# A change to a kernel

A Trainium2 kernel in raw Bass. Each change is traced through the code before it is run; then its result is given, and at the end why.

## The inputs

From the reference program:

~~~python
kernel_name = 'mk_prb_d1_jaxref_r8_6e9a6e'
~~~

The reference program's inputs, by name, type and shape:

~~~text
L0_attn_x: float32 [16, 256, 256]
L0_attn_wq: float32 [256, 256]
L0_attn_wk: float32 [256, 256]
L0_attn_wv: float32 [256, 256]
L0_attn_wo: float32 [256, 256]
L0_attn_fq1_w: float32 [16, 16]
L0_attn_fq1_b: float32 [16]
L0_attn_fq2_w: float32 [16, 16]
L0_attn_fq2_b: float32 [16]
L0_attn_fk1_w: float32 [16, 16]
L0_attn_fk1_b: float32 [16]
L0_attn_fk2_w: float32 [16, 16]
L0_attn_fk2_b: float32 [16]
L0_attn_norm_w: float32 [16]
L0_ffn_router_w: float32 [8, 256]
L0_ffn_gate_w: float32 [8, 512, 256]
L0_ffn_up_w: float32 [8, 512, 256]
L0_ffn_down_w: float32 [8, 256, 512]
~~~

## The kernel

This version passes the check below. Parts that the changes do not touch are left out, as marked.

~~~python
from contextlib import ExitStack
import concourse.bass as bass
from concourse import mybir
from concourse.alu_op_type import AluOpType as ALU
F32 = mybir.dt.float32
F32R = mybir.dt.float32r
BF16 = mybir.dt.bfloat16
I32 = mybir.dt.int32
U32 = mybir.dt.uint32
ACT = mybir.ActivationFunctionType
X_AXIS = mybir.AxisListType.X
P = 128
NT = 4096
D = 256
KC = D // P
BLK = 512
NBLK = NT // BLK
TT = BLK // P
DK = 16
HH = P // DK
PAIRS = HH // 2
NE = 8
# ... lines 23 to 32 left out
WE = KC * NI * 2 + IC * D
PIECES = 8
PW = WE // PIECES
NPAIR = 2 * PAIRS
NS = 8
# ... lines 38 to 46 stand in the diff
    def link(self, ins):
        ins.then_inc(self.sem, 1)
        self.n += 1
        self.eng.wait_ge(self.sem, self.n if self.base is None else self.base + self.n)
class TileCounts:
# ... lines 52 to 62 left out
    def step(self):
        self.eng.reg_mov(self.present, self.following)
def build(nc, x, wqk_nat, small, wvr, wo, wffn, out):
    ctx = ExitStack()
    with ctx:
        def sb(name, shape, dt=F32):
            return ctx.enter_context(nc.sbuf_tensor(name, shape, dt))
        def ps(name, shape, dt=F32):
            return ctx.enter_context(nc.psum_tensor(name, shape, dt))
        def sem(name):
            return ctx.enter_context(nc.semaphore(name))
        x_blk = x.rearrange("(s t p) d -> s p t d", t=TT, p=P)
# ... lines 75 to 79 left out
        head_mean = sb("head_mean", [P, P])
        causal = sb("causal", [P, P])
        before = sb("before", [P, P], BF16)
        ones_bf = sb("ones_bf", [P, P], BF16)
# ... lines 84 to 88 left out
        eps = sb("eps", [P, 1])
# ... lines 90 to 105 left out
        idx_acc = sb("idx_acc", [P, NE, 2, NT // P])
# ... lines 107 to 113 left out
        xa = sb1("xa", [P, TT, D])
# ... lines 115 to 120 left out
        ln_o = sb1("ln_o", [P, 2, BLK])
# ... lines 122 to 132 left out
        qz = sb1("qz", [P, 2, 2, BLK])
# ... lines 134 to 136 left out
        s_sb = sb1("s_sb", [P, NS, 4, P])
        sq = sb1("sq", [P, 2, BLK])
        rstd_o = sb1("rstd_o", [P, 2, BLK])
        on = sb1("on", [P, 2, BLK])
        on_hi = sb1("on_hi", [P, 2, BLK], F32R)
        on_lo = sb1("on_lo", [P, 2, BLK], F32R)
        xr = sb1("xr", [P, TT, D])
        yout = sb1("yout", [P, TT, D])
# ... lines 145 to 155 left out
        slot = sb1("slot", [P, TT, NE])
        slot_lo = sb1("slot_lo", [P, TT * NE, 2], BF16)
        slot_hi = sb1("slot_hi", [P, TT * NE, 2], BF16)
        oh_lo = sb1("oh_lo", [P, TT * NE, P], BF16)
# ... lines 160 to 171 left out
        gT_lo = sb2("gT_lo", [P, KC, FT], F32R)
        sg = sb2("sg", [P, IC, FT])
        h = sb2("h", [P, IC, FT])
        h_hi = sb2("h_hi", [P, IC, FT], F32R)
        h_lo = sb2("h_lo", [P, IC, FT], F32R)
# ... lines 177 to 195 stand in the diff
                 "ls_ok ex_ok sel_ok rank_ps rank_ok slot_ok lo_ok oh_ok idx_ps idx_ok w_ok table_in wtab_in "
                 "dve_step pool_step tab_ok w_in wsplit "
# ... lines 198 to 215 left out
        def _(sp):
            sp.dma_start(xa[:, :, :], x_blk[0]).then_inc(x_in, DMA)
            sp.dma_start(smalls[:, :], small).then_inc(small_in, DMA)
            sp.dma_start(nat, wqk_nat).then_inc(natural, DMA)
            sp.dma_start(wvr_raw, wvr).then_inc(vo_in, DMA)
            sp.dma_start(wo_raw, wo).then_inc(vo_in, DMA)
            sp.wait_ge(split_ok, 2)
            for piece in range(PIECES):
                cols = slice(piece * PW, (piece + 1) * PW)
                sp.dma_start(w_raw[:, cols], wffn[0][:, cols]).then_inc(w_in, DMA)
            def tokens_out(s):
                sp.dma_start(table_blk[s][:, :, 0:D], xna[:, :, :]).then_inc(table_in, DMA)
# ... lines 228 to 257 stand in the diff
            sp.dma_start(out_blk[NBLK - 1], yout[:, :, :]).then_inc(yout_free, DMA)
            for e in range(1, NE + 1):
                next_weights(e)
        @block.gpsimd
        def _(pool):
# ... lines 263 to 265 left out
            g.memset(causal[:, :], 1.0).then_inc(pool_step, 1)
            g.memset(before[:, :], 1.0).then_inc(pool_step, 1)
# ... lines 268 to 283 left out
            g.tensor_scalar(head_mean[:, :], head_mask[:, :, :].rearrange("p h d -> p (h d)"), 1.0 / DK, None,
                            ALU.mult).then_inc(masks, 1)
# ... lines 286 to 296 left out
            g.memset(yout[:, 0, 0:1], 0.0).then_inc(yout_free, DMA)
# ... lines 298 to 308 left out
            def add_rows():
                for sub, landed in enumerate((scattered_a, scattered_b)):
                    pool.indirect_dma_start(
                        out=out, out_offset=bass.IndirectOffsetOnAxis(ap=s_idx[:, sub:sub + 1], axis=0),
                        in_=ybuf[:, sub, :], in_offset=None, compute_op=ALU.add).then_inc(landed, DMA)
# ... lines 314 to 332 left out
            step = pool.alloc_register("pool_steps")
            pool.reg_mov(step, 13)
            def link(ins):
                ins.then_inc(pool_step, 1)
                pool.wait_ge(pool_step, pool.snap(step) + 1)
# ... lines 338 to 359 left out
            def scatter():
# ... lines 361 to 367 left out
                for sub, (scaled, landed) in enumerate(((ya_ok, scattered_a), (yd_ok, scattered_b))):
                    pool.wait_ge(scaled, n)
                    pool.sem_inc(pool_gate, 1)
                    pool.indirect_dma_start(
                        out=out, out_offset=bass.IndirectOffsetOnAxis(ap=s_idx[:, sub:sub + 1], axis=0),
                        in_=ybuf[:, sub, :], in_offset=None, compute_op=ALU.add).then_inc(landed, DMA)
# ... lines 374 to 405 left out
        def _(act):
            a = nc.scalar
            a.preload_act_table_set("natural_log_exp_and_others")
            def token_rstd(s):
                act.wait_ge(var_ok, s + 1)
                a.activation(ln_x[:, :], var_eps[:, :], ACT.Ln).then_inc(ln_x_ok, 1)
                act.wait_ge(ln_x_ok, s + 1)
# ... lines 413 to 419 stand in the diff
                act.wait_ge(on_ok, 2 * s + half + 1)
                a.activation(on_hi[:, half, :], on[:, half, :], ACT.Copy).then_inc(onhi_ok, 1)
            def front(s, banks=xt_banks):
                for c in range(KC):
                    act.wait_ge(xt_ps, KC * s + c + 1)
                    a.activation(xT_hi[:, c, :], banks[c][:, :], ACT.Copy).then_inc(xhi_ok, 1)
            def one_hot_tokens(s):
                act.wait_ge(slot_ok, s + 1)
                a.activation(oh_rhs[:, :, 0, :], oh_hi[:, :, :], ACT.Copy, scale=part[:, 0:1])
                for t in range(TT):
                    e = slice(t * NE, (t + 1) * NE)
# ... lines 431 to 437 stand in the diff
                act.wait_ge(xstat_ok, s + 1)
                if not first:
                    act.wait_ge(table_in, DMA * s)
                    act.wait_ge(xt_ps, KC * s)
                for t in range(TT):
                    last = a.activation(xna[:, t, :], xa[:, t, :], ACT.Identity, bias=nmr_x[:, t:t + 1],
                                        scale=rstd_x[:, t:t + 1])
                last.then_inc(xn_ok, 1)
            def queries_masked(s, half):
                act.wait_ge(qk_ok, 4 * s + half + 2)
                for par in range(2):
# ... lines 449 to 455 stand in the diff
                a.activation(w_hi[par][:, bass.ds(c0, PW)], w_raw[:, bass.ds(c0, PW)], ACT.Copy).then_inc(whi_ok, 1)
            def values_out(s, t):
                act.wait_ge(v_ps, TT * s + (1, 3, 2, 4)[t])
                a.activation(vz[:, t, :, 0:4:3, :], values_banks[t][:, 0:D].rearrange("p (g e d) -> p g e d", e=2, d=DK),
                             ACT.Copy).then_inc(v_ok, 1)
            def keys_by_token(s, half):
                act.wait_ge(kt_ps, 2 * s + half + 1)
                a.activation(k_tok[:, half, :, :].rearrange("p b m -> p (b m)"), kt_banks[half][:, 0:2 * P],
                             ACT.Copy).then_inc(kt_ok, 1)
# ... lines 465 to 506 stand in the diff
                f, bank = fused_order[i]
                act.wait_ge(fused_ps, i + 1)
                a.activation(wqk_hi[:, f, :, :].rearrange("p c n -> p (c n)"), bank[:, :], ACT.Copy).then_inc(setup_act, 1)
            fused_hi(0)
            fused_hi(1)
            front(0, S)
            fused_hi(2)
            fused_hi(3)
            act.wait_ge(setup_dve, 1)
# ... lines 516 to 536 stand in the diff
            act.reg_mov(done, 0)
            wcol = act.alloc_register("act_weight_col")
            act.reg_mov(wcol, 0)
            def tokens_hi(n):
                a.activation(gT_hi[:, :, :].rearrange("p c t -> p (c t)"), A[0][:, :], ACT.Copy).then_inc(ghi_ok, 1)
            def token_weights(n):
                act.wait_ge(xg_free, n + 2)
                a.activation(w_tok[:, bass.ds(n * (SUB * NE), SUB * NE)].rearrange("p (a e) -> p a e", a=SUB),
                             xg[:, :, D:AUG], ACT.Copy).then_inc(wt_ok, 1)
            def outputs_a(t):
# ... lines 547 to 550 left out
                a.activation(ybuf[:, 0, :], O[0][:, 0:D], ACT.Copy, scale=w_tok[:, bass.ds(c, 1)]).then_inc(ya_ok, 1)
# ... lines 552 to 587 left out
        def _(dve):
# ... lines 589 to 591 left out
            def norm_stats(s, chain):
                dve.wait_ge(x_in, DMA * s + DMA)
                for t in range(TT):
                    last = v.bn_stats(stats[:, t, :], xa[:, t, :])
                chain.link(last)
                dve.sem_inc(dve_gate, 1)
                for t in range(TT):
                    last = v.bn_aggr(mv[:, t, :], stats[:, t, :])
                chain.link(last)
                v.tensor_scalar(var_eps[:, :], mv[:, :, 1], LN_EPS, None, ALU.add).then_inc(var_ok, 1)
            def norm_refine(s, chain):
                dve.wait_ge(rs0_ok, s + 1)
                chain.link(v.tensor_tensor(newton[:, :], rstd_x[:, :], rstd_x[:, :], ALU.mult))
                chain.link(v.tensor_tensor(newton[:, :], newton[:, :], var_eps[:, :], ALU.mult))
                chain.link(v.tensor_scalar(newton[:, :], newton[:, :], -0.5, 1.5, ALU.mult, ALU.add))
                chain.link(v.tensor_tensor(rstd_x[:, :], rstd_x[:, :], newton[:, :], ALU.mult))
                v.scalar_tensor_tensor(nmr_x[:, :], mv[:, :, 0], -1.0, rstd_x[:, :], ALU.mult, ALU.mult).then_inc(xstat_ok, 1)
            def tokens_low(s, c, banks=xt_banks):
                dve.wait_ge(xhi_ok, KC * s + c + 1)
                v.tensor_tensor(xT_lo[:, c, :], banks[c][:, :], xT_hi[:, c, :].bitcast(F32), ALU.subtract).then_inc(xlo_ok, 1)
            def logits_out(s, half):
                dve.wait_ge(v_ok, TT * s + 2 * half + 2)
                v.tensor_copy(lg[:, half, :], values_banks[half][:, D:AUG])
# ... lines 615 to 631 stand in the diff
                v.tensor_tensor(ls[:, :, :], lg[:, :, :], mx[:, :].unsqueeze(2).to_broadcast([P, TT, NE]),
                                ALU.subtract).then_inc(ls_ok, 1)
            def softmax_tail(s, chain):
                dve.wait_ge(ex_ok, s + 1)
                chain.link(v.tensor_reduce(sm[:, :], ex[:, :, :], axis=X_AXIS, op=ALU.add))
                chain.link(v.reciprocal(sm[:, :], sm[:, :]))
                chain.link(v.tensor_tensor(pr[:, :, :], ex[:, :, :], sm[:, :].unsqueeze(2).to_broadcast([P, TT, NE]),
                                           ALU.mult))
            def choose(s, step, chain, first=False):
# ... lines 641 to 649 left out
                if step == 2:
                    chain.link(v.tensor_tensor(c_gt[:, :, :, :], c_gt[:, :, :, :], pf, ALU.mult))
                    chain.link(v.tensor_reduce(cum[:, :, :], c_gt[:, :, :, :], axis=X_AXIS, op=ALU.add))
                    chain.link(v.tensor_scalar(keep[:, :, :], cum[:, :, :], TOP_P, None, ALU.is_le))
                    v.tensor_copy(sel[:, :, :], keep[:, :, :]).then_inc(sel_ok, 1)
# ... lines 655 to 667 stand in the diff
                chain.link(v.tensor_tensor(keep[:, :, :], keep[:, :, :],
                                           from_end[:, :].unsqueeze(2).to_broadcast([P, TT, NE]), ALU.mult))
                dve.wait_ge(rank_ok, s + 1)
                chain.link(v.tensor_tensor(slot[:, :, :], slot[:, :, :], keep[:, :, :], ALU.add))
# ... lines 672 to 685 left out
            def one_hot(s, part):
                n = TT * NE // 2
                ins = one_hot_rows(oh_lo, lo_iota, slot_lo, slice(part * n, part * n + n))
                if part == 1:
                    ins.then_inc(lo_ok, 1)
# ... lines 691 to 694 left out
            def head_norm(s, half, chain):
                dve.wait_ge(ro_ok, 2 * s + half + 1)
                v.tensor_tensor(on[:, half, :], O[half][:, :], rstd_o[:, half, :], ALU.mult).then_inc(on_ok, 1)
            def state(s, half):
                dve.wait_ge(kv_ps, 2 * s + half + 1)
# ... lines 700 to 716 stand in the diff
                dve.wait_ge(whi_ok, piece + 1)
# ... lines 718 to 773 stand in the diff
            dve.wait_ge(masks, 1)
            for f, bank in fused_order:
                v.tensor_tensor(feat[:, f, :].rearrange("p (h d) -> p h d", h=HH), head_mask[:, :, :],
                                smalls[:, f * DK:(f + 1) * DK].unsqueeze(1).to_broadcast([P, HH, DK]),
                                ALU.mult).then_inc(feat_ok, 1)
# ... lines 779 to 782 left out
            v.tensor_scalar(bq2[:, :], smalls[:, 4 * DK + 1:4 * DK + 2], DK ** -0.5, None,
                            ALU.mult).then_inc(setup_dve, 1)
            def fused_lo(i):
                f, bank = fused_order[i]
                dve.wait_ge(setup_act, i + 1)
                v.tensor_tensor(wqk_lo[:, f, :, :].rearrange("p c n -> p (c n)"), bank[:, :],
                                wqk_hi[:, f, :, :].rearrange("p c n -> p (c n)").bitcast(F32),
                                ALU.subtract).then_inc(fused_ok, 1)
# ... lines 791 to 805 left out
            v.memset(mx[:, :], 0.0).then_inc(y_ok, 2)
            v.memset(sm[:, :], 0.0).then_inc(idx_ok, 1)
# ... lines 808 to 830 stand in the diff
            v.tensor_copy(idx_all[:, 0:NE * (NT // P)], idx_f[:, :, :].rearrange("p e n -> p (e n)")).then_inc(tab_ok, 1)
# ... lines 832 to 835 left out
            v.memset(h[:, :, 0:1], 0.0).then_inc(h_free, IC)
# ... lines 837 to 846 stand in the diff
            dve.reg_mov(wcol, 0)
            def tokens_lo(n):
                dve.wait_ge(ghi_ok, n + 1)
                v.tensor_tensor(gT_lo[:, :, :].rearrange("p c t -> p (c t)"), A[0][:, :],
                                gT_hi[:, :, :].rearrange("p c t -> p (c t)").bitcast(F32), ALU.subtract).then_inc(glo_ok, 1)
            def outputs_b(t):
# ... lines 853 to 856 left out
                v.tensor_scalar(ybuf[:, 1, :], O[1][:, 0:D], w_tok[:, bass.ds(c + NE, 1)], None, ALU.mult).then_inc(yd_ok, 1)
# ... lines 858 to 862 left out
            def tile(e, quarter=None):
# ... lines 864 to 868 left out
                for ic in range(IC):
                    dve.wait_ge(silu_ok, t * IC + (ic + 1))
                    v.tensor_tensor(h[:, ic, :], sg[:, ic, :], bank_gu(ic)[:, FT:2 * FT], ALU.mult).then_inc(h_free, 1)
# ... lines 872 to 892 left out
        def _(pe):
            mm = nc.tensor.matmul
            def product(out_ap, l_hi, l_lo, r_hi, r_lo, n, k):
                mm(out_ap, l_hi, r_hi, start=(k == 0), stop=False)
                mm(out_ap, l_hi, r_lo, start=False, stop=False)
                return mm(out_ap, l_lo, r_hi, start=False, stop=(k == n - 1))
            def transposes(s, c, banks=xt_banks):
                pe.wait_ge(xn_ok, s + 1)
                for t in range(TT):
                    last = nc.tensor.transpose(banks[c][:, t * P:(t + 1) * P], xna[:, t, c * P:(c + 1) * P], ident[:, :])
                last.then_inc(xt_ps, 1)
            def project(bank, f, half):
                w = slice(half * P, (half + 1) * P)
                for c in range(KC):
                    last = product(bank[:, :], wqk_hi[:, f, c, w], wqk_lo[:, f, c, w], xT_hi[:, c, :], xT_lo[:, c, :], KC, c)
                return last
            def values_logits(s, t):
                tok = slice(t * P, (t + 1) * P)
                for c in range(KC):
# ... lines 912 to 941 stand in the diff
                    for b in range(2):
# ... lines 943 to 949 stand in the diff
                        w = vz[:, t, half * PAIRS + g, 2 * par:2 * par + 2, :].rearrange("p a d -> p (a d)")
                        last = mm(O[half][32 * g:32 * g + 32, t * P:(t + 1) * P], w, s_sb[:, (PAIRS * quad + g) % NS, n, :],
                                  start=(chunk == 0 and n == 0), stop=True, skip_group_check=True, tile_position=(0, 32 * g))
# ... lines 953 to 974 stand in the diff
                pe.wait_ge(qk_ok, 4 * s + (1, 4)[half])
                for b in range(2):
                    tok = slice(2 * b * P, (2 * b + 1) * P)
                    o = nc.tensor.transpose(kt_banks[half][:, b * P:(b + 1) * P], k[:, half, tok], ident[:, :])
                o.then_inc(kt_ps, 1)
            def state(s, half):
                pe.wait_ge(kt_ok, 2 * s + half + 1)
                for b in range(2):
# ... lines 983 to 1057 stand in the diff
            pe.wait_ge(natural, DMA)
            for i, (f, bank) in enumerate(fused_order):
                pe.wait_ge(feat_ok, i + 1)
                for kc in range(KC):
# ... lines 1062 to 1065 left out
                if i == 1:
                    for c in range(KC):
                        transposes(0, c, S)
# ... lines 1069 to 1090 stand in the diff
            done = pe.alloc_register("pe_tiles")
            pe.reg_mov(done, 0)
# ... lines 1093 to 1100 left out
            pe.wait_ge(y_ok, 2 * NBLK + 2)
            def tile(ep, par, load_count=False):
# ... lines 1103 to 1117 left out
                for ic in range(IC):
                    pe.wait_ge(hlo_ok, t * IC + (ic + 1))
                    w = slice(down0 + ic * D, down0 + (ic + 1) * D)
                    for sub in range(SUB):
                        tok = slice(sub * P, (sub + 1) * P)
# ... lines 1123 to 1163 left out
~~~

## The check

Each version is built for the chip and then run in the instruction-level simulator with its race detector on. The run must end, and the outputs must be finite and agree with the reference within bounds. A version can fail by a data race, a semaphore race, a deadlock, NaN or inf, wrong values, a read of memory that it has not written, or a refusal by the build. The simulator fills memory that was never written with NaN and refuses most reads of bytes that still belong to an earlier tile.

## Change 1, to the kernel above

~~~diff
--- before.py
+++ after.py
@@ -38,9 +38,6 @@
 LAG = 2
 WARM = 12
 DMA = 16
-def pair(p):
-    g = p % 2 * 2
-    return p // 4, p // 2 % 2, (g, g + 1)
 class Chain:
     def __init__(self, eng, sem, base=None):
         self.eng, self.sem, self.base, self.n = eng, sem, base, 0
@@ -177,19 +174,25 @@
         w_tok = sb2("w_tok", [P, (NE * MAX_TILES + 1) * SUB * NE])
         w_hi.append(sb2("w_hi1", [P, WE], F32R))
         w_lo.append(sb2("w_lo1", [P, WE], F32R))
-        A = [ps(f"A{i}", [P, 512]) for i in range(4)]
+        ring = ps("ring", [P, 3, 512])
+        A = [ps("A0", [P, 512]), ps("A1", [P, 512]), ring[:, 1, :], ps("A3", [P, 512])]
         S_both = ps("S", [P, 2, 512])
         S = [S_both[:, i, :] for i in range(2)]
-        k_banks = [(A[0], A[2]), (A[3], A[0])]
-        q_banks = [(A[1], A[3]), (A[2], A[1])]
-        values_banks = [A[0], A[1], A[2], A[3]]
-        fused_order = [(2, k_banks[0][0]), (3, k_banks[0][1]), (0, q_banks[0][0]), (1, q_banks[0][1])]
-        kt_banks = [A[0], A[3]]
-        wo_banks = [A[2], A[1]]
-        rank_bank = idx_bank = A[0]
-        ms_bank = A[1]
-        xt_banks = [A[2], A[0]]
-        O = [ps(f"O{i}", [P, 512]) for i in range(2)]
+        O = [ring[:, 0, :], ring[:, 2, :]]
+        score_banks = [(S_both[:, :, :], ring[:, 0:2, :]), (S_both[:, :, :], ring[:, 0:3:2, :]),
+                       (S_both[:, :, :], ring[:, 1:3, :]), (S_both[:, :, :], ring[:, 1:3, :])]
+        ring_first = (1, 0, 0, 0)
+        k_banks = [(A[3], A[0]), (A[0], A[3])]
+        q_banks = [(A[1], A[2]), (A[1], A[2])]
+        values_banks = [A[0], A[1], A[3], A[3]]
+        kt_banks = [A[0], A[1]]
+        wo_banks = [A[3], A[0]]
+        last_wo_banks = [A[2], A[1]]
+        rank_bank, last_rank_bank = A[2], A[1]
+        idx_bank, last_idx_bank = A[1], A[3]
+        ms_banks = S
+        xt_banks = [A[3], A[0]]
+        fused_order = [(3, A[0]), (2, A[3]), (1, A[2]), (0, A[1])]
         names = ("small_in vo_in natural masks counts feat_ok fused_ps fused_ok split_ok setup_dve setup_act "
                  "x_in xn_ok xt_ps xhi_ok xlo_ok lg_ok proj_ps t2_ok qk_ok qz_ok xstat_ok v_ps v_ok kt_ps kt_ok kv_ps kv_ok "
                  "s_ps s_ok pv_ps sq_ok ms_ps ro_ok var_ok rs0_ok ln_x_ok ln_o_ok on_ok onhi_ok onlo_ok wo_ps xr_in yout_free y_ok "
@@ -228,30 +231,30 @@
             sp.wait_ge(xn_ok, 1)
             tokens_out(0)
             sp.dma_start(xa[:, :, :], x_blk[1]).then_inc(x_in, DMA)
-            def first_half(s, first, more, last=False):
+            def round_of(s, first, last, more):
                 if not first:
                     sp.wait_ge(y_ok, 2 * s)
                     sp.dma_start(xr[:, :, :], x_blk[s - 1]).then_inc(xr_in, DMA)
+                if not last:
+                    sp.wait_ge(xn_ok, s + 2)
+                    tokens_out(s + 1)
+                if more:
+                    sp.dma_start(xa[:, :, :], x_blk[s + 2]).then_inc(x_in, DMA)
                 sp.wait_ge(w_ok, s + 1)
                 sp.dma_start(table_blk[s][:, :, D:AUG], wgt[:, :, :]).then_inc(wtab_in, DMA)
                 if not first:
                     sp.wait_ge(y_ok, 2 * s + 2)
                     sp.dma_start(out_blk[s - 1], yout[:, :, :]).then_inc(yout_free, DMA)
-                if not last:
-                    sp.wait_ge(xn_ok, s + 2)
-                    tokens_out(s + 1)
-                if more:
-                    sp.dma_start(xa[:, :, :], x_blk[s + 2]).then_inc(x_in, DMA)
             def next_weights(e):
                 for piece in range(PIECES):
                     cols = slice(piece * PW, (piece + 1) * PW)
                     sp.wait_ge(wsplit, PIECES * (e - 1) + piece + 1)
                     sp.dma_start(w_raw[:, cols], wffn[min(e, NE - 1)][:, cols]).then_inc(w_in, DMA)
-            first_half(0, True, True)
-            with sp.Fori(0, NBLK - 3) as s:
-                first_half(s + 1, False, True)
-            first_half(NBLK - 2, False, False)
-            first_half(NBLK - 1, False, False, True)
+            round_of(0, True, False, True)
+            with sp.Fori(1, NBLK - 2) as s:
+                round_of(s, False, False, True)
+            round_of(NBLK - 2, False, False, False)
+            round_of(NBLK - 1, False, True, False)
             sp.wait_ge(y_ok, 2 * NBLK)
             sp.dma_start(xr[:, :, :], x_blk[NBLK - 1]).then_inc(xr_in, DMA)
             sp.wait_ge(y_ok, 2 * NBLK + 2)
@@ -413,7 +416,7 @@
                 a.activation(rstd_x[:, :], ln_x[:, :], ACT.Exp, scale=-0.5).then_inc(rs0_ok, 1)
             def head_rstd(s, half):
                 act.wait_ge(ms_ps, 2 * s + half + 1)
-                a.activation(ln_o[:, half, :], ms_bank[:, :], ACT.Ln, bias=eps[:, 0:1]).then_inc(ln_o_ok, 1)
+                a.activation(ln_o[:, half, :], ms_banks[half][:, :], ACT.Ln, bias=eps[:, 0:1]).then_inc(ln_o_ok, 1)
                 act.wait_ge(ln_o_ok, 2 * s + half + 1)
                 a.activation(rstd_o[:, half, :], ln_o[:, half, :], ACT.Exp, scale=-0.5).then_inc(ro_ok, 1)
             def heads_hi(s, half):
@@ -431,7 +434,7 @@
                     last = a.activation(oh_rhs[:, e, 1, :], oh_hi[:, e, :], ACT.Copy, scale=tile_no[:, t:t + 1])
                 last.then_inc(oh_ok, 1)
             def keys2(s, half):
-                act.wait_ge(proj_ps, 4 * s + (1, 4)[half])
+                act.wait_ge(proj_ps, 8 * s + (1, 7)[half])
                 a.activation(t2k[:, half, :], k_banks[half][1][:, :], ACT.Identity,
                              bias=smalls[:, 4 * DK + 3:4 * DK + 4]).then_inc(t2_ok, 1)
             def norm_apply(s, first=False):
@@ -449,7 +452,7 @@
                     last = a.activation(qz[:, half, par, :], q[:, half, :], ACT.Copy, scale=parity[:, par:par + 1])
                 last.then_inc(qz_ok, 1)
             def queries2(s, half):
-                act.wait_ge(proj_ps, 4 * s + half + 2)
+                act.wait_ge(proj_ps, 8 * s + (3, 5)[half])
                 a.activation(t2q[:, half, :], q_banks[half][1][:, :], ACT.Identity, bias=bq2[:, 0:1],
                              scale=DK ** -0.5).then_inc(t2_ok, 1)
             def high_piece(par, c0):
@@ -465,42 +468,41 @@
             def squares(s, half):
                 act.wait_ge(pv_ps, 4 * s + 2 * (half + 1))
                 a.activation(sq[:, half, :], O[half][:, :], ACT.Square).then_inc(sq_ok, 1)
-            def first_half(s, first, last):
-                if not first:
-                    squares(s - 1, 1)
+            def round_of(s, first, last):
+                queries_masked(s, 0)
                 values_out(s, 0)
                 values_out(s, 2)
+                values_out(s, 1)
+                if not last:
+                    token_rstd(s + 1)
                 if not first:
-                    head_rstd(s - 1, 1)
                     heads_hi(s - 1, 1)
-                values_out(s, 1)
                 values_out(s, 3)
                 keys_by_token(s, 0)
+                queries2(s, 1)
                 act.wait_ge(ls_ok, s + 1)
                 a.activation(ex[:, :, :], ls[:, :, :], ACT.Exp).then_inc(ex_ok, 1)
                 if not last:
-                    token_rstd(s + 1)
-                if not first:
+                    norm_apply(s + 1)
+                if last:
                     one_hot_tokens(s - 1)
-                queries2(s, 1)
                 keys2(s, 1)
                 queries_masked(s, 1)
-                if not last:
-                    norm_apply(s + 1)
+                if not first and not last:
+                    one_hot_tokens(s - 1)
+                squares(s, 0)
                 keys_by_token(s, 1)
-                squares(s, 0)
-            def second_half(s, last):
                 if not last:
                     front(s + 1)
                 if last:
                     one_hot_tokens(s)
+                    return
+                squares(s, 1)
                 head_rstd(s, 0)
-                if not last:
-                    keys2(s + 1, 0)
-                    queries2(s + 1, 0)
+                keys2(s + 1, 0)
                 heads_hi(s, 0)
-                if not last:
-                    queries_masked(s + 1, 0)
+                head_rstd(s, 1)
+                queries2(s + 1, 0)
             token_rstd(0)
             norm_apply(0, True)
             def fused_hi(i):
@@ -516,21 +518,19 @@
             act.wait_ge(counts, 1)
             keys2(0, 0)
             queries2(0, 0)
-            queries_masked(0, 0)
-            first_half(0, True, False)
-            with act.Fori(0, NBLK - 2) as s:
-                second_half(s, False)
-                first_half(s + 1, False, False)
-            second_half(NBLK - 2, False)
-            first_half(NBLK - 1, False, True)
-            second_half(NBLK - 1, True)
+            round_of(0, True, False)
+            with act.Fori(1, NBLK - 1) as s:
+                round_of(s, False, False)
+            round_of(NBLK - 1, False, True)
             act.wait_ge(w_in, PIECES * DMA)
             for piece in range(PIECES // 2):
                 high_piece(0, piece * PW)
             squares(NBLK - 1, 1)
             for piece in range(PIECES // 2, PIECES):
                 high_piece(0, piece * PW)
+            head_rstd(NBLK - 1, 0)
             head_rstd(NBLK - 1, 1)
+            heads_hi(NBLK - 1, 0)
             heads_hi(NBLK - 1, 1)
             a.preload_act_table_set("silu_and_others")
             done = act.alloc_register("act_tiles")
@@ -615,17 +615,21 @@
                 v.tensor_copy(lg[:, half + 2, :], values_banks[half + 2][:, D:AUG]).then_inc(lg_ok, 1)
             def queries(s, half):
                 dve.wait_ge(t2_ok, 4 * s + half + 2)
+                dve.wait_ge(proj_ps, 8 * s + (4, 6)[half])
                 v.scalar_tensor_tensor(q[:, half, :], q_banks[half][0][:, :], smalls[:, 4 * DK:4 * DK + 1], t2q[:, half, :],
                                        ALU.add, ALU.mult).then_inc(qk_ok, 1)
             def keys(s, half):
                 dve.wait_ge(t2_ok, 4 * s + (1, 4)[half])
+                dve.wait_ge(proj_ps, 8 * s + (2, 8)[half])
                 v.scalar_tensor_tensor(k[:, half, :], k_banks[half][0][:, :], smalls[:, 4 * DK + 2:4 * DK + 3],
                                        t2k[:, half, :], ALU.add, ALU.mult).then_inc(qk_ok, 1)
             def masked_scores(s, p):
+                quad, b = p // 2, p % 2
+                banks = score_banks[quad][b ^ ring_first[quad]]
                 dve.wait_ge(s_ps, 2 * NPAIR * s + 2 * p + 2)
-                v.tensor_tensor(s_sb[:, 2 * p % NS:2 * p % NS + 2, :, :].rearrange("p a n c -> p (a n) c"),
-                                S_both[:, :, :].rearrange("p a (n c) -> p (a n) c", n=4),
-                                causal[:, :].unsqueeze(1).to_broadcast([P, 8, P]), ALU.mult).then_inc(s_ok, 1)
+                v.tensor_tensor(s_sb[:, 2 * p % NS:2 * p % NS + 2, :, :],
+                                banks.rearrange("p a (n c) -> p a n c", n=4),
+                                causal[:, :].unsqueeze(1).unsqueeze(1).to_broadcast([P, 2, 4, P]), ALU.mult).then_inc(s_ok, 1)
             def softmax_head(s, chain):
                 dve.wait_ge(lg_ok, 2 * s + 2)
                 chain.link(v.tensor_reduce(mx[:, :], lg[:, :, :], axis=X_AXIS, op=ALU.max))
@@ -655,13 +659,13 @@
                     if not first:
                         dve.wait_ge(wtab_in, DMA * s)
                     v.tensor_tensor(wgt[:, :, :], pr[:, :, :], keep[:, :, :], ALU.mult).then_inc(w_ok, 1)
-            def slots(s, step, chain):
+            def slots(s, step, chain, bank=rank_bank):
                 if step == 0:
                     dve.wait_ge(rank_ps, s + 1)
                     for t in range(TT):
                         chain.link(v.tensor_tensor(base[:, t + 1, :], base[:, t, :],
-                                                   rank_bank[:, TT * NE + t * NE:TT * NE + (t + 1) * NE], ALU.add))
-                    v.tensor_tensor(slot[:, :, :], rank_bank[:, 0:TT * NE].rearrange("p (t e) -> p t e", t=TT),
+                                                   bank[:, TT * NE + t * NE:TT * NE + (t + 1) * NE], ALU.add))
+                    v.tensor_tensor(slot[:, :, :], bank[:, 0:TT * NE].rearrange("p (t e) -> p t e", t=TT),
                                     base[:, 0:TT, :], ALU.add).then_inc(rank_ok, 1)
                     return
                 chain.link(v.tensor_scalar(keep[:, :, :], keep[:, :, :], -1.0, 1.0, ALU.mult, ALU.add))
@@ -700,17 +704,17 @@
                 v.tensor_tensor(kv[:, half, :, :], kt_banks[half][:, 2 * P:4 * P].rearrange("p (n m) -> p n m", n=2),
                                 head_mask[:, :, :].rearrange("p h d -> p (h d)").unsqueeze(1).to_broadcast([P, 2, P]),
                                 ALU.mult).then_inc(kv_ok, 1)
-            def add_residual(s, i):
+            def add_residual(s, i, banks=wo_banks):
                 if i == 0:
                     dve.wait_ge(xr_in, DMA * s + DMA)
                     dve.wait_ge(yout_free, DMA * s + DMA)
                 dve.wait_ge(wo_ps, 2 * s + i + 1)
-                v.tensor_tensor(yout[:, 2 * i:2 * i + 2, :], wo_banks[i][:, :].rearrange("p (t d) -> p t d", t=2),
+                v.tensor_tensor(yout[:, 2 * i:2 * i + 2, :], banks[i][:, :].rearrange("p (t d) -> p t d", t=2),
                                 xr[:, 2 * i:2 * i + 2, :], ALU.add).then_inc(y_ok, 1)
-            def add_indices(s):
+            def add_indices(s, bank=idx_bank):
                 dve.wait_ge(idx_ps, s + 1)
                 v.tensor_tensor(idx_acc[:, :, :, :].rearrange("p e a n -> p (e a n)"),
-                                idx_bank[:, :], idx_acc[:, :, :, :].rearrange("p e a n -> p (e a n)"),
+                                bank[:, :], idx_acc[:, :, :, :].rearrange("p e a n -> p (e a n)"),
                                 ALU.add).then_inc(idx_ok, 1)
                 v.tensor_scalar(tile_no[:, :], tile_no[:, :], float(TT), None, ALU.add)
             def first_low_piece(piece):
@@ -718,56 +722,65 @@
                 cols = slice(piece * PW, (piece + 1) * PW)
                 v.tensor_tensor(w_lo[0][:, cols], w_raw[:, cols], w_hi[0][:, cols].bitcast(F32),
                                 ALU.subtract).then_inc(wsplit, 1)
-            def first_half(s, first, last, chain):
+            def round_of(s, first, last, chain):
+                if not last:
+                    norm_stats(s + 1, chain)
+                if last:
+                    one_hot(s - 1, 0)
                 logits_out(s, 0)
                 masked_scores(s, 0)
-                if not first:
-                    one_hot(s - 1, 1)
-                    head_norm(s - 1, 1, chain)
+                masked_scores(s, 1)
                 logits_out(s, 1)
-                masked_scores(s, 1)
+                if not last:
+                    norm_refine(s + 1, chain)
                 softmax_head(s, chain)
-                if not last:
-                    norm_stats(s + 1, chain)
-                softmax_tail(s, chain)
-                masked_scores(s, 2)
                 state(s, 0)
                 queries(s, 1)
-                if not last:
-                    norm_refine(s + 1, chain)
+                if last:
+                    one_hot(s - 1, 1)
+                masked_scores(s, 2)
+                masked_scores(s, 3)
+                softmax_tail(s, chain)
+                keys(s, 1)
                 choose(s, 0, chain)
-                masked_scores(s, 3)
-                keys(s, 1)
                 choose(s, 1, chain)
+                if last:
+                    add_indices(s - 1)
                 choose(s, 2, chain, first)
+                if last:
+                    masked_scores(s, 4)
+                    slots(s, 0, chain, last_rank_bank)
+                    masked_scores(s, 5)
+                    slots(s, 1, chain)
+                    add_residual(s - 1, 0)
+                    one_hot(s, 0)
+                    one_hot(s, 1)
+                    masked_scores(s, 6)
+                    state(s, 1)
+                    add_residual(s - 1, 1)
+                    masked_scores(s, 7)
+                    return
+                if not first:
+                    one_hot(s - 1, 0)
                 masked_scores(s, 4)
+                masked_scores(s, 5)
                 if not first:
                     add_residual(s - 1, 0)
                     add_residual(s - 1, 1)
-                slots(s, 0, chain)
-                masked_scores(s, 5)
+                    one_hot(s - 1, 1)
+                masked_scores(s, 6)
                 state(s, 1)
+                masked_scores(s, 7)
+                for c in range(KC):
+                    tokens_low(s + 1, c)
                 if not first:
                     add_indices(s - 1)
-                if last:
-                    slots(s, 1, chain)
-                    one_hot(s, 0)
-            def second_half(s, last, chain):
-                if not last:
-                    slots(s, 1, chain)
-                masked_scores(s, 6)
-                if last:
-                    one_hot(s, 1)
-                if not last:
-                    for c in range(KC):
-                        tokens_low(s + 1, c)
-                    one_hot(s, 0)
-                masked_scores(s, 7)
+                slots(s, 0, chain)
+                slots(s, 1, chain)
                 head_norm(s, 0, chain)
-                if not last:
-                    keys(s + 1, 0)
-                if not last:
-                    queries(s + 1, 0)
+                keys(s + 1, 0)
+                head_norm(s, 1, chain)
+                queries(s + 1, 0)
             chain = Chain(dve, dve_step, None)
             norm_stats(0, chain)
             dve.wait_ge(small_in, DMA)
@@ -808,23 +821,20 @@
             dve.wait_ge(counts, 1)
             keys(0, 0)
             queries(0, 0)
-            first_half(0, True, False, chain)
+            round_of(0, True, False, chain)
             dve.reg_mov(chain_reg, chain.n)
-            with dve.Fori(0, NBLK - 2) as s:
+            with dve.Fori(1, NBLK - 1) as s:
                 chain = Chain(dve, dve_step, dve.snap(chain_reg))
-                second_half(s, False, chain)
-                first_half(s + 1, False, False, chain)
+                round_of(s, False, False, chain)
                 dve.reg_add(chain_reg, chain_reg, chain.n)
             chain = Chain(dve, dve_step, dve.snap(chain_reg))
-            second_half(NBLK - 2, False, chain)
-            first_half(NBLK - 1, False, True, chain)
-            second_half(NBLK - 1, True, chain)
+            round_of(NBLK - 1, False, True, chain)
             chain.link(v.tensor_scalar(cum[0:1, 0, :], base[0:1, 0, :], float(FT - 1), None, ALU.add))
             chain.link(v.tensor_copy(cnt_i[:, :], cum[0:1, 0, :]))
             chain.link(v.tensor_scalar(cnt_i[:, :], cnt_i[:, :], FT.bit_length() - 1, None, ALU.arith_shift_right))
             chain.link(v.memset(n_tiles[:, NE:NE + 1], MIN_TILES))
             chain.link(v.tensor_scalar(n_tiles[:, 0:NE], cnt_i[:, :], MIN_TILES, None, ALU.max))
-            add_indices(NBLK - 1)
+            add_indices(NBLK - 1, last_idx_bank)
             dve.wait_ge(idx_ok, NBLK + 1)
             chain.link(v.scalar_tensor_tensor(idx_f[:, :, :], idx_acc[:, :, 1, :], float(P), idx_acc[:, :, 0, :],
                                               ALU.mult, ALU.add))
@@ -837,10 +847,11 @@
             v.memset(h[:, :, 3:4], 0.0).then_inc(wt_ok, 1)
             for piece in range(PIECES // 2, PIECES):
                 first_low_piece(piece)
+            head_norm(NBLK - 1, 0, chain)
             head_norm(NBLK - 1, 1, chain)
             outputs_low(NBLK - 1, 1)
             for i in range(2):
-                add_residual(NBLK - 1, i)
+                add_residual(NBLK - 1, i, last_wo_banks)
             done = dve.alloc_register("dve_tiles")
             dve.reg_mov(done, 0)
             wcol = dve.alloc_register("dve_weight_col")
@@ -912,30 +923,32 @@
                     o = product(values_banks[t][:, 0:AUG], xT_hi[:, c, tok], xT_lo[:, c, tok],
                                 wvr_hi[:, c, :], wvr_lo[:, c, :], KC, c)
                 o.then_inc(v_ps, 1)
-            def scores(s, p, first=False):
-                half, chunk, gs = pair(p)
-                if p == 4:
+            def scores(s, quad, first=False):
+                half, chunk = quad // 2, quad % 2
+                if quad == 2:
                     pe.wait_ge(qk_ok, 4 * s + 4)
-                if p == 0 or p == 4:
+                if chunk == 0:
                     pe.wait_ge(qz_ok, 2 * s + half + 1)
-                if p or not first:
-                    pe.wait_ge(s_ok, NPAIR * s + p)
+                if quad == 0 and not first:
+                    pe.wait_ge(on_ok, 2 * s - 1)
+                    pe.wait_ge(ln_o_ok, 2 * s)
+                if quad == 1 and not first:
+                    pe.wait_ge(on_ok, 2 * s)
+                if quad:
+                    pe.wait_ge(s_ok, NPAIR * s + 2 * quad)
                 for n in range(2):
                     t = n * 2 + chunk
                     tok = slice(t * P, (t + 1) * P)
-                    for b, g in enumerate(gs):
+                    for g in range(PAIRS):
                         rows = slice(32 * g, 32 * g + 32)
-                        last = mm(S[b][:, n * 2 * P:(n + 1) * 2 * P], k[rows, half, tok], qz[rows, half, :, tok],
+                        bank = score_banks[quad][(g // 2) ^ ring_first[quad]][:, g % 2, :]
+                        last = mm(bank[:, n * 2 * P:(n + 1) * 2 * P], k[rows, half, tok], qz[rows, half, :, tok],
                                   start=True, stop=True, tile_position=(32 * g, 0))
                         if n == 1:
                             last.then_inc(s_ps, 1)
-            def values(s, quad, first=False):
+            def values(s, quad):
                 half, chunk = quad // 2, quad % 2
-                if quad == 0 and not first:
-                    pe.wait_ge(on_ok, 2 * s - 1)
                 if quad == 0:
-                    pe.wait_ge(v_ok, TT * s + 2)
-                if quad == 1:
                     pe.wait_ge(v_ok, TT * s + TT)
                 if chunk == 1:
                     pe.wait_ge(kv_ok, 2 * s + half + 1)
@@ -943,7 +956,7 @@
                         second = slice((2 * b + 1) * P, (2 * b + 2) * P)
                         mm(O[half][:, second], kv[:, half, b, :], q[:, half, second], start=False, stop=True,
                            skip_group_check=True)
-                pe.wait_ge(s_ok, NPAIR * s + 2 * (quad + 1))
+                pe.wait_ge(s_ok, NPAIR * s + 2 * (quad + 1) + (2 if quad == 0 else 0))
                 for n in range(4):
                     t, par = n // 2 * 2 + chunk, n % 2
                     for g in range(PAIRS):
@@ -953,22 +966,22 @@
                 last.then_inc(pv_ps, 1)
             def mean_squares(s, half):
                 pe.wait_ge(sq_ok, 2 * s + half + 1)
-                mm(ms_bank[:, :], head_mean[:, :], sq[:, half, :], start=True, stop=True).then_inc(ms_ps, 1)
-            def slot_tokens(s):
+                mm(ms_banks[half][:, :], head_mean[:, :], sq[:, half, :], start=True, stop=True).then_inc(ms_ps, 1)
+            def slot_tokens(s, bank=idx_bank):
                 pe.wait_ge(oh_ok, s + 1)
                 pe.wait_ge(lo_ok, s + 1)
                 for e in range(NE):
                     for t in range(TT):
                         n = t * NE + e
-                        o = mm(idx_bank[:, e * 64:(e + 1) * 64], oh_lo[:, n, :],
+                        o = mm(bank[:, e * 64:(e + 1) * 64], oh_lo[:, n, :],
                                oh_rhs[:, n, :, :].rearrange("p a n -> p (a n)"), start=(t == 0), stop=(t == TT - 1))
                 o.then_inc(idx_ps, 1)
-            def output_projection(s, i):
+            def output_projection(s, i, banks=wo_banks):
                 pe.wait_ge(onlo_ok, 2 * s + 2)
                 for t in (2 * i, 2 * i + 1):
                     tok = slice(t * P, (t + 1) * P)
                     for half in range(2):
-                        o = product(wo_banks[i][:, t % 2 * D:(t % 2 + 1) * D], on_hi[:, half, tok], on_lo[:, half, tok],
+                        o = product(banks[i][:, t % 2 * D:(t % 2 + 1) * D], on_hi[:, half, tok], on_lo[:, half, tok],
                                     wo_hi[:, half, :], wo_lo[:, half, :], 2, half)
                 o.then_inc(wo_ps, 1)
             def keys_by_token(s, half):
@@ -983,75 +996,75 @@
                     rhs = vz[:, 2 * b, half * PAIRS:(half + 1) * PAIRS, 0:4:3, :]
                     o = mm(kt_banks[half][:, (2 + b) * P:(3 + b) * P], k_tok[:, half, b, :], rhs, start=True, stop=True)
                 o.then_inc(kv_ps, 1)
-            def ranks(s):
+            def ranks(s, bank=rank_bank):
                 pe.wait_ge(sel_ok, s + 1)
                 chosen = sel[:, :, :].rearrange("p t e -> p (t e)")
-                mm(rank_bank[:, 0:TT * NE], before[:, :], chosen, start=True, stop=True)
-                mm(rank_bank[:, TT * NE:2 * TT * NE], ones_bf[:, :], chosen, start=True, stop=True).then_inc(rank_ps, 1)
-            def first_half(s, first):
+                mm(bank[:, 0:TT * NE], before[:, :], chosen, start=True, stop=True)
+                mm(bank[:, TT * NE:2 * TT * NE], ones_bf[:, :], chosen, start=True, stop=True).then_inc(rank_ps, 1)
+            def round_of(s, first, last):
                 pe.wait_ge(qk_ok, 4 * s + 1)
                 if first:
                     pe.wait_ge(split_ok, 2)
                 values_logits(s, 0)
                 values_logits(s, 2)
                 pe.wait_ge(qk_ok, 4 * s + 2)
+                values_logits(s, 1)
                 scores(s, 0, first)
+                pe.wait_ge(lg_ok, 2 * s + 1)
+                values_logits(s, 3)
+                keys_by_token(s, 0)
+                pe.wait_ge(s_ok, NPAIR * s + 1)
+                project(q_banks[1][1], 1, 1).then_inc(proj_ps, 1)
+                pe.wait_ge(lg_ok, 2 * s + 2)
+                project(q_banks[1][0], 0, 1).then_inc(proj_ps, 1)
+                state(s, 0)
+                scores(s, 1, first)
+                project(k_banks[1][1], 3, 1).then_inc(proj_ps, 1)
+                pe.wait_ge(kv_ok, 2 * s + 1)
+                project(k_banks[1][0], 2, 1).then_inc(proj_ps, 1)
+                values(s, 0)
+                values(s, 1)
+                if last:
+                    pe.wait_ge(qk_ok, 4 * s + 3)
+                    slot_tokens(s - 1)
+                scores(s, 2)
+                if last:
+                    pe.wait_ge(idx_ok, s + 1)
+                    ranks(s, last_rank_bank)
                 if not first:
-                    mean_squares(s - 1, 1)
-                    pe.wait_ge(ln_o_ok, 2 * s)
-                values_logits(s, 1)
-                values_logits(s, 3)
-                pe.wait_ge(lg_ok, 2 * s + 1)
-                keys_by_token(s, 0)
-                scores(s, 1)
-                project(q_banks[1][0], 0, 1)
-                pe.wait_ge(lg_ok, 2 * s + 2)
-                project(q_banks[1][1], 1, 1).then_inc(proj_ps, 1)
-                state(s, 0)
-                scores(s, 2)
-                values(s, 0, first)
-                project(k_banks[1][0], 2, 1)
-                pe.wait_ge(kv_ok, 2 * s + 1)
-                project(k_banks[1][1], 3, 1).then_inc(proj_ps, 1)
-                scores(s, 3)
-                if not first:
-                    pe.wait_ge(qk_ok, 4 * s + 3)
                     output_projection(s - 1, 0)
                     output_projection(s - 1, 1)
-                scores(s, 4)
-                values(s, 1)
+                if last:
+                    pe.wait_ge(rank_ok, s + 1)
                 keys_by_token(s, 1)
-                ranks(s)
-                scores(s, 5)
-                state(s, 1)
-                pe.wait_ge(rank_ok, s + 1)
-                if not first:
-                    slot_tokens(s - 1)
-                    pe.wait_ge(on_ok, 2 * s)
-            def second_half(s, last):
+                scores(s, 3)
                 if not last:
                     pe.wait_ge(y_ok, 2 * s + 1)
                     transposes(s + 1, 0)
-                scores(s, 6)
+                    pe.wait_ge(y_ok, 2 * s + 2)
+                    transposes(s + 1, 1)
+                state(s, 1)
+                if last:
+                    pe.wait_ge(y_ok, 2 * s + 1)
+                    slot_tokens(s, last_idx_bank)
                 values(s, 2)
+                values(s, 3)
+                if not first and not last:
+                    slot_tokens(s - 1)
                 if not last:
-                    pe.wait_ge(idx_ok, s + 1)
-                    transposes(s + 1, 1)
-                pe.wait_ge(y_ok, 2 * s + 2)
+                    ranks(s)
                 mean_squares(s, 0)
-                scores(s, 7)
                 if last:
-                    pe.wait_ge(idx_ok, s + 1)
-                    slot_tokens(s)
-                if not last:
-                    pe.wait_ge(xlo_ok, KC * s + 2 * KC)
-                    project(k_banks[0][0], 2, 0)
-                    project(k_banks[0][1], 3, 0).then_inc(proj_ps, 1)
-                    pe.wait_ge(ln_o_ok, 2 * s + 1)
-                    project(q_banks[0][0], 0, 0)
-                    pe.wait_ge(kv_ok, 2 * s + 2)
-                    project(q_banks[0][1], 1, 0).then_inc(proj_ps, 1)
-                values(s, 3)
+                    mean_squares(s, 1)
+                    return
+                pe.wait_ge(xlo_ok, KC * s + 2 * KC)
+                project(k_banks[0][1], 3, 0).then_inc(proj_ps, 1)
+                project(k_banks[0][0], 2, 0).then_inc(proj_ps, 1)
+                mean_squares(s, 1)
+                pe.wait_ge(rank_ok, s + 1)
+                project(q_banks[0][1], 1, 0).then_inc(proj_ps, 1)
+                pe.wait_ge(idx_ok, s + 1)
+                project(q_banks[0][0], 0, 0).then_inc(proj_ps, 1)
             pe.wait_ge(pool_step, 6)
             for _ in range(WARM):
                 mm(O[0][:, 0:P], ident[:, :], ident[:, :], start=True, stop=True)
@@ -1069,22 +1082,16 @@
             pe.wait_ge(fused_ps, 4)
             pe.nop().then_inc(split_ok, 1)
             pe.wait_ge(xlo_ok, KC)
-            for i, (banks, f) in enumerate(((k_banks[0], 2), (q_banks[0], 0))):
-                pe.wait_ge(fused_ok, 2 * i + 2)
-                project(banks[0], f, 0)
-                project(banks[1], f + 1, 0).then_inc(proj_ps, 1)
-            first_half(0, True)
-            with pe.Fori(0, NBLK - 2) as s:
-                second_half(s, False)
-                first_half(s + 1, False)
-            second_half(NBLK - 2, False)
-            first_half(NBLK - 1, False)
-            second_half(NBLK - 1, True)
-            pe.wait_ge(ln_o_ok, 2 * NBLK - 1)
-            mean_squares(NBLK - 1, 1)
-            output_projection(NBLK - 1, 0)
+            for i, (f, bank) in enumerate(fused_order):
+                pe.wait_ge(fused_ok, i + 1)
+                project(bank, f, 0).then_inc(proj_ps, 1)
+            round_of(0, True, False)
+            with pe.Fori(1, NBLK - 1) as s:
+                round_of(s, False, False)
+            round_of(NBLK - 1, False, True)
             pe.wait_ge(ln_o_ok, 2 * NBLK)
-            output_projection(NBLK - 1, 1)
+            output_projection(NBLK - 1, 0, last_wo_banks)
+            output_projection(NBLK - 1, 1, last_wo_banks)
             pe.nop().then_inc(xg_free, 1)
             pe.nop().then_inc(y_ps, SUB)
             pe.wait_ge(tab_ok, 1)
~~~

### Trace

1. Hunks in order.
- `pair` removed.
- PSUM: A0, A1, A3, `ring` (R0 = `O[0]`, R1 = `A[2]`, R2 = `O[1]`), S0, S1. New `score_banks`, `ring_first`, `ms_banks = S`, `last_*` banks, reordered `fused_order`.
- SP: `round_of`; `tokens_out` and the `xa` load move ahead of the `w_ok` wait.
- ACT: `head_rstd` reads `ms_banks[half]`; `proj_ps` waits become 8s+(1,7) and 8s+(3,5); the halves merge; the tail gains half 0.
- DVE: `queries` and `keys` wait on `proj_ps`; `masked_scores` reads `score_banks`; bank arguments; merged round; tail.
- PE: `scores` per quad over four banks; `values` waits on `v_ok` and `s_ok` change; bank arguments; merged round; each `project` increments `proj_ps`.

2. PSUM space: A0, A1, A3 are 3 banks, `ring` 3, `S` 2, total 8 banks of 2 KiB, 16384 bytes per partition, as before (4+2+2). It fits exactly.

3. Score banks by quad (PAIRS = 4, NPAIR = 8), index `(g // 2) ^ ring_first[quad]`:
- quad 0: g0→R0, g1→R1, g2→S0, g3→S1.
- quad 1: g0,1→S; g2→R0, g3→R2 (`ring[:, 0:3:2, :]`).
- quads 2 and 3: g0,1→S; g2→R1, g3→R2.
The four row tiles write four different banks, which the Trainium skill's "PSUM — Partial Sum Buffer" requires of different row tiles that write at the same time. DVE pair p uses `b ^ ring_first[quad]` with b = p % 2: p0 reads R0,R1; p1 S; p2 S; p3 R0,R2; p4 S; p5 R1,R2; p6 S; p7 R1,R2. `s_ps` gets 4 per quad, 16 per round; p waits 16s+2p+2, the g1 or g3 matmul of n = 1. Counts agree. The operand has one PSUM input and an SBUF broadcast, legal on DVE.

4. `proj_ps`. Setup: f3→A0 (1), f2→A3 (2), f1→A2 (3), f0→A1 (4). `k_banks[0] = (A3, A0)`: `keys2` reads A0 at 1, `keys` reads A3 at 2. `q_banks[0] = (A1, A2)`: `queries2` reads A2 at 3, `queries` A1 at 4. In the round: `q_banks[1][1]` 5, `q_banks[1][0]` 6, `k_banks[1][1]` 7, `k_banks[1][0]` 8, then 9 to 12 for s+1. All eight waits name the right write. `t2_ok` order on ACT (keys2 0, queries2 0, queries2 1, keys2 1) and `qk_ok` order on DVE (keys 0, queries 0, queries 1, keys 1) still match (1,4) and half+2.

5. Round 0, first part: does anything block or collide?
- `values_logits` 0→A0 and 2→A3 follow `qk_ok` 1, which follows the reads of both banks. 1→A1 follows `qk_ok` 2. `v_ps` order 0,2,1,3 matches `(1, 3, 2, 4)`.
- `scores(0,0)` writes R1 = A2, read by `queries2` before `qk_ok` 2.
- `values_logits(0,3)`→A3 follows `lg_ok` 1; `logits_out(0,0)` waits `v_ok` 2 (tiles 0 and 2) and then copies from A0 and A3. `keys_by_token(0,0)`→A0 lies behind the same wait.
- `project(q_banks[1][1])`→R1 follows `s_ok` 1, which is p0's read. A1 follows `lg_ok` 2, itself behind `v_ok` 4.
- DVE `norm_stats(1)` needs `x_in` 32; SP issues that load after `xn_ok` 1. ACT `token_rstd(1)` needs `var_ok` 2 from it. No cycle.
- `scores(0,1)` waits `s_ok` 2, so p0 and p1 have released R0 and S. k projections: A3 behind `lg_ok` 2, A0 behind `kv_ok` 1.

6. `values(s,0)` writes `O[0]` = R0, which holds quad 1 scores until p3 reads them. The wait is `NPAIR * s + 2 * (quad + 1) + (2 if quad == 0 else 0)` = 8s+4, and p3 raises `s_ok` to 8s+4. The extra 2 closes this one. `start` at chunk 0, n 0 clears the bits in each quadrant g, so the score writes leave no stale accumulation.

7. Round 0, middle. `scores(0,2)` waits `qk_ok` 4, `qz_ok` 2, `s_ok` 4. `qk_ok` 4 needs `keys2(0,1)`, behind ACT `norm_apply(1)`: `xstat_ok` 2, `table_in` 16, `xt_ps` 2, all reachable. R1 was read by `queries2(0,1)` before `qk_ok` 3; R2 by p3. `keys_by_token(0,1)`→A1 waits `qk_ok` 4. `scores(0,3)` waits `s_ok` 6, so p4 and p5 are done. The transposes into A3 and A0 pass `y_ok` 1 and 2 from the preset `then_inc(y_ok, 2)`. `state(0,1)` waits `kt_ok` 2 from ACT, behind `squares(0,0)` at `pv_ps` 2. PE reaches `values(0,2)` without a hang.

8. `values(s,2)`: half 1, chunk 0, output `O[1]` = R2. Who last wrote R2, and has it been read? PE order is `scores(s, 3)`, transposes, `state(s, 1)`, `values(s, 2)`. `scores(s,3)` put g3 into R2; the reader is `masked_scores(s, 7)`, which raises `s_ok` to 8s+8. The wait in `values` for quad 2 is 8s+6+0: 6 at s = 0, 30 at s = 3, 62 at s = 7, against 8, 32, 64. `scores(s,3)` has already waited for 8s+6, so this wait adds nothing.

9. Does another wait between `scores(s,3)` and `values(s,2)` cover p7?
- `y_ok` 2s+1 and 2s+2 come from the preset in round 0 and in the middle rounds from `add_residual(s - 1, ·)`, placed before `masked_scores(s, 6)` on DVE; the last round waits here only for 2s+1, from `add_residual(s - 1, 0)`, which also stands before `masked_scores(s, 6)`.
- `xn_ok` s+2 comes from ACT `norm_apply`, earlier still.
- `kt_ok` 2s+2 comes from ACT `keys_by_token(s, 1)`, which waits only on `kt_ps`.
- `kv_ok` is waited only when `chunk == 1`; `v_ok` only when `quad == 0`.
None does. Before the last round the DVE order is `masked_scores(s, 6)`, `state(s, 1)`, `masked_scores(s, 7)`, and DVE `state(s,1)` waits `kv_ps` from the PE `state(s, 1)` that stands directly before `values(s,2)`. So PE starts writing `O[1][32g:32g+32, 0:128]` and `256:384` just as DVE is released, one instruction ahead of its read of `ring[:, 1:3, :]`, which covers those bytes. The PE write and the DVE read of R2 are unordered, in round 0 and every round after, including the last, where `add_residual(s - 1, 1)` stands between DVE `state(s, 1)` and `masked_scores(s, 7)` and PE also waits for `y_ok` 2s+1, `oh_ok` and `lo_ok`, none of which needs `masked_scores(s, 7)`. The Trainium skill's "PSUM — Partial Sum Buffer" states that two engines on one bank and quadrant collide; besides, the g3 scores get overwritten.

10. Remaining places, briefly. `values(s,3)` waits 8s+8, enough for `s_sb` slots 4 to 7. `ranks(s)`→R1 and `mean_squares(s,0)`→S0 follow it on PE, so p6 and p7 are done. The next `scores(s,0)` waits `on_ok` 2s−1 for R0 and `ln_o_ok` 2s for S; quad 1 waits `on_ok` 2s for R2. `q_banks[0][1]` = R1 waits `rank_ok`; A1 waits `idx_ok` s+1. `outputs_low` and the half-0 caller of it stand in lines left out and are not judged.

11. Weighing. Space, operands and semaphore counts close, and round 0 runs to `values(0,2)` without a hang. There the write to R2 has no order against `masked_scores(0,7)` on any schedule, since the extra 2 on `s_ok` is given to quad 0 only. Wrong values would follow, but the race detector should stop first. The forecast is a data race on PSUM bank R2.

Verdict before the run: it fails with a data race (chance of passing: 4 in 100).

### Result

The version failed with a data race.

~~~text
PsumBankConflict: PSUM bank conflict (core 0): DVE READ(ring) and the earlier PE WRITE(ring) both use PSUM bank 2, partitions 0-31, and nothing orders them: the earlier instruction is PE instruction #199 and engine DVE is only synchronized with PE instructions through #190.
Prior Instruction I-2951 :  PE Matmult out=[dt.float32@ring_set+1280:[[1536, 32], [1, 128]]] in=[dt.float32@s_sb_set+256:[[4096, 128], [1, 128]], dt.float32@vz_set+1280:[[2048, 128], [1, 32]]] start_tensor_calc=False stop_tensor_calc=True tile_size=(128, 32) tile_position=(0, 0) 
Current Instruction I-1677 : DVE TensorTensor wait:S[s_ps]>=16 out=[dt.float32@s_sb_set+3072:[[4096, 128], [1, 1024]]] in=[dt.float32@ring_set+512:[[1536, 128], [1, 1024]], dt.float32@causal_set:[[128, 128], [0, 2], [0, 4], [1, 128]]] op=AluOpType.mult  update:S[s_ok]++1
~~~

## Trying a fix

Steps 8 and 9 found this: PE #199 is the quad 2, n = 2, g = 0 write to `O[1]` at `ring_set+1280`; DVE's `masked_scores(0, 7)`, at `s_ps` 16, reads that bank. Quad 2 needs quad 0's extra two `s_ok` counts, so the wait must follow p7.

~~~diff
--- before.py
+++ after.py
@@ -957,5 +957,5 @@
                         mm(O[half][:, second], kv[:, half, b, :], q[:, half, second], start=False, stop=True,
                            skip_group_check=True)
-                pe.wait_ge(s_ok, NPAIR * s + 2 * (quad + 1) + (2 if quad == 0 else 0))
+                pe.wait_ge(s_ok, NPAIR * s + 2 * (quad + 1) + (2 if chunk == 0 else 0))
                 for n in range(4):
                     t, par = n // 2 * 2 + chunk, n % 2
~~~

Quad 2 now waits for 8s+8, which p7 raises after its read of R2; quads 0, 1 and 3 keep 8s+4, 8s+4 and 8s+8. The risk is a deadlock, but p7 needs only `scores(s, 3)`, the PE `state(s, 1)` and, in the last round, the projections, all ahead of the wait. Bank reuse recounts cleanly elsewhere. What remains is a fault resting on left-out lines such as `outputs_low`, so a pass is likely. Chance of passing: 90 in 100.

The patched version passed the check.

The run confirms that 8s+8 for quad 2 orders the write after p7's read and that no deadlock follows; the patched version was not run on a chip. It cures the fault, giving up overlap of `values(s, 2)` with that read. The forecast's "p7 needs only" is too narrow: `add_residual(s - 1, ·)` stands before p7 from round 1 on and also waits `xr_in` and `yout_free`; the last round adds `idx_ps` and `rank_ps`.

## Why change 1 failed

Before the change, `O` had banks of its own, so the plain wait on `s_ok` sufficed: it had only to cover the scores in `s_sb`.

The rule is in the message and in the Trainium skill's "PSUM — Partial Sum Buffer": two engines on one bank and quadrant must be ordered by a semaphore. On a chip, overlap raises a collision error with wrong data, and a write landing first overwrites the g3 scores in columns 0:128 and 256:384; not run.

The trace in hindsight. Steps 8 and 9 decided it: they set the count that `values(s, 2)` waited for against the one that its bank's last reader raises, and found no wait in between to cover the gap. Step 6 holds for the patched version too, which applies the same extra 2 to both quads with `chunk == 0`. Step 10 set aside `outputs_low` and its half-0 caller as left out; the repair does not touch them and the patched version passed in the simulator.

To carry over. When two uses share a PSUM bank, as the accumulator and the scores do here, find for each use's first write the last reader of the earlier contents and the semaphore value that reader produces, and check that some wait before the write covers it. When a wait is raised for one half of a loop, recount it for the other half too.
